# A change to a kernel

A Trainium2 kernel in Tile for eight cores. Each change is traced through the code before it is run; then its result is given, and at the end why.

## The inputs

From the reference program:

~~~python
kernel_name = 'mk_xattn_ffn_d1_seqx_r4_475a6a'
~~~

The reference program's inputs, by name, type and shape, before any split over the cores:

~~~text
x: bfloat16 [2, 512, 512]
ctx_2048: bfloat16 [2, 1024, 512]
L0_xattn_q_w: bfloat16 [512, 512]
L0_xattn_q_b: bfloat16 [512]
L0_xattn_k_w: bfloat16 [512, 512]
L0_xattn_k_b: bfloat16 [512]
L0_xattn_v_w: bfloat16 [512, 512]
L0_xattn_v_b: bfloat16 [512]
L0_xattn_k_img_w: bfloat16 [512, 512]
L0_xattn_k_img_b: bfloat16 [512]
L0_xattn_v_img_w: bfloat16 [512, 512]
L0_xattn_v_img_b: bfloat16 [512]
L0_xattn_o_w: bfloat16 [512, 512]
L0_xattn_o_b: bfloat16 [512]
L0_xattn_norm_q_w: bfloat16 [512]
L0_xattn_norm_k_w: bfloat16 [512]
L0_xattn_norm_k_img_w: bfloat16 [512]
L0_ffn_in_gamma: bfloat16 [512]
L0_ffn_in_beta: bfloat16 [512]
L0_ffn_agg_w: bfloat16 [512, 512]
L0_ffn_agg_b: bfloat16 [512]
L0_ffn_pn_gamma: bfloat16 [512]
L0_ffn_pn_beta: bfloat16 [512]
L0_ffn_d1_w: bfloat16 [512, 2048]
L0_ffn_d1_b: bfloat16 [2048]
L0_ffn_d2_w: bfloat16 [2048, 512]
L0_ffn_d2_b: bfloat16 [512]
L0_ffn_bc_w: bfloat16 [512, 512]
L0_ffn_bc_b: bfloat16 [512]
L0_ffn_gate_w: bfloat16 [512, 512]
L0_ffn_gate_b: bfloat16 [512]
L0_ffn_out_gamma: bfloat16 [512]
L0_ffn_out_beta: bfloat16 [512]
~~~

## The kernel

This version passes the check below.

~~~python
import math
import concourse.bass as bass
from concourse import mybir
from concourse.masks import make_identity
BF = mybir.dt.bfloat16
F32 = mybir.dt.float32
AF = mybir.ActivationFunctionType
ALU = mybir.AluOpType
AX = mybir.AxisListType
A8 = ("core_a", "core_b", "hbm")
A4 = ("core_b", "hbm")
def input_shard_spec():
    s = {"ctx_2048": ("core_a", None, None)}
    for n in ("q", "k", "v", "k_img", "v_img"):
        s[f"L0_xattn_{n}_w"] = (A4, None)
        s[f"L0_xattn_{n}_b"] = (A4,)
    for n in ("q", "k", "k_img"):
        s[f"L0_xattn_norm_{n}_w"] = (A4,)
    s["L0_ffn_d1_w"] = (None, A8)
    s["L0_ffn_d1_b"] = (A8,)
    s["L0_ffn_d2_w"] = (A8, None)
    return s
ERF_P = [-2.72614225801306e-10, 2.77068142495902e-08, -2.10102402082508e-06, -5.69250639462346e-05,
         -7.34990630326855e-04, -2.95459980854025e-03, -1.60960333262415e-02]
ERF_Q = [0.0, 0.0, -1.45660718464996e-05, -2.13374055278905e-04, -1.68282697438203e-03, -7.37332916720468e-03,
         -1.42647390514189e-02]
def kernel(tc, ins, outs):
    nc = tc.nc
    V, S, G, T = nc.vector, nc.scalar, nc.gpsimd, nc.tensor
    out = outs[0]
    X = lambda n: ins["L0_xattn_" + n]
    Fn = lambda n: ins["L0_ffn_" + n]
    with tc.sbuf_pool(name="sb", bufs=1) as sb, tc.psum_pool(name="psc", bufs=2) as psc, \
            tc.psum_pool(name="poz", bufs=1) as poz, tc.psum_pool(name="pm", bufs=2) as pm, tc.manual_schedule():
        _n = [0]
        def tl(shape, dt=F32, name=None):
            _n[0] += 1
            return sb.tile(shape, dt, name=(name or "t") + str(_n[0]))
        r_ss = tl([128, 8, 12], F32, "r_ss")
        r_al = tl([128, 8, 1], BF, "r_al")
        rst9 = [tl([128, 9, 8], F32, "rst9") for _ in range(4)]
        r_at = tl([128, 8, 64], BF, "r_at")
        r_fin = tl([128, 8, 512], BF, "r_fin")
        shared = [r_ss, r_al, r_at, r_fin]
        pm_i = [0]
        def bank(dt=F32):
            return pm.tile([128, 512 if dt == F32 else 1024], dt, name="m")
        with tc.collective(replica_groups=[list(range(8))], shared_outs=[t[:] for t in shared] + [t[:, 0:8, :] for t in rst9], sems=8) as cc:
            sems = list(cc.sems)
            ctx = tl([128, 8, 512], BF, "ctx")
            csrc = ins["ctx_2048"][0].rearrange("(t p) c -> p t c", p=128)
            wn = {}
            for n in ("k_img", "k", "q", "v_img", "v"):
                wn[n] = tl([128, 512], BF, "w" + n)
            vec = tl([45, 128], BF, "vec")
            row = lambda ap: ap.rearrange("(r f) -> r f", f=128)
            chunked = lambda ap: ap.rearrange("(t p) c -> p t c", p=128)
            one = lambda ap: ap.rearrange("(o f) -> o f", o=1)
            D = nc.sync.dma_start
            vecK = tl([5, 128], BF, "vecK")
            vecA = tl([2, 128], BF, "vecA")
            xs = tl([128, 4, 512], BF, "xs")
            qb = tl([1, 128], BF, "qb")
            bS = nc.sync.partition_id()
            xsrc = ins["x"][bass.ds(bS // 4, 1)].rearrange("o (t p) c -> p (o t) c", p=128)
            S.dma_start(out=wn["k_img"][:], in_=X("k_img_w")[:, :])
            S.dma_start(out=ctx[:, 0:2], in_=csrc[:, 0:2])
            D(out=xs[:, 0:2], in_=xsrc[:, 0:2])
            S.dma_start(out=wn["k"][:], in_=X("k_w")[:, :])
            D(out=xs[:, 2:4], in_=xsrc[:, 2:4])
            S.dma_start(out=ctx[:, 2:4], in_=csrc[:, 2:4])
            G.dma_start(out=vecA[0:1, :], in_=row(X("k_b")[:]))
            G.dma_start(out=vecA[1:2, :], in_=row(X("k_img_b")[:]))
            D(out=ctx[:, 4:6], in_=csrc[:, 4:6])
            D(out=ctx[:, 6:8], in_=csrc[:, 6:8])
            D(out=wn["q"][:], in_=X("q_w")[:, :])
            D(out=wn["v_img"][:], in_=X("v_img_w")[:, :])
            D(out=wn["v"][:], in_=X("v_w")[:, :])
            G.dma_start(out=qb[:], in_=one(X("q_b")[:]))
            for r, ap in enumerate((X("norm_q_w"), X("norm_k_w"), X("norm_k_img_w"), X("v_b"), X("v_img_b"))):
                G.dma_start(out=vecK[r:r + 1, :], in_=row(ap[:]))
            own = tl([128, 4, 512], BF, "own")
            D(out=own[:], in_=chunked(X("o_w")[:, :]))
            for r, ap in ((0, Fn("d1_b")), (2, Fn("in_gamma")), (6, Fn("in_beta")), (10, Fn("agg_b")), (14, Fn("pn_gamma")),
                          (18, Fn("pn_beta")), (22, Fn("d2_b")), (26, X("o_b"))):
                k = ap.shape[0] // 128
                D(out=vec[r:r + k, :], in_=row(ap[:]))
            for b in range(2):
                D(out=vec[30 + 4 * b:34 + 4 * b, :], in_=ins["x"][b, 511, :].rearrange("(c f) -> c f", f=128))
            aggw = tl([128, 4, 512], BF, "aggw")
            D(out=aggw[:], in_=chunked(Fn("agg_w")[:, :]))
            d1 = tl([128, 4, 256], BF, "d1")
            D(out=d1[:], in_=chunked(Fn("d1_w")[:, :]))
            d2 = tl([128, 2, 512], BF, "d2")
            D(out=d2[:], in_=chunked(Fn("d2_w")[:, :]))
            rows = tl([1, 3, 512], BF, "rows")
            for i, ap in enumerate((X("o_b"), Fn("bc_b"), Fn("gate_b"))):
                D(out=rows[:, i], in_=one(ap[:]))
            bcw = tl([128, 4, 512], BF, "bcw")
            D(out=bcw[:], in_=chunked(Fn("bc_w")[:, :]))
            gw = tl([128, 4, 512], BF, "gw")
            D(out=gw[:], in_=chunked(Fn("gate_w")[:, :]))
            xres = tl([128, 512], BF, "xres")
            for b in range(2):
                D(out=xres[64 * b:64 * b + 64, :], in_=ins["x"][b, bass.ds(bS * 64, 64), :])
            og = tl([128, 512], BF, "og")
            D(out=og[:], in_=one(Fn("out_gamma")[:]).broadcast_to([128, 512]))
            ob = tl([128, 512], BF, "ob")
            D(out=ob[:], in_=one(Fn("out_beta")[:]).broadcast_to([128, 512]))
            S.preload_act_table_set("natural_log_exp_and_others")
            ones = tl([128, 512], BF, "ones")
            V.memset(ones[:], 1.0)
            ident = tl([128, 128], BF, "ident")
            make_identity(nc, ident[:])
            bV = V.partition_id()
            sq2 = tl([128, 128], F32, "sq2")
            V.memset(sq2[:], math.sqrt(2.0) / 512.0)
            onesm = tl([128, 128], BF, "onesm")
            V.memset(onesm[:], 1.0)
            V.memset(onesm[0:1, :], 0.0)
            ind = tl([128, 4], F32, "ind")
            V.memset(ind[:], 0.0)
            for h in range(4):
                V.memset(ind[32 * h:32 * h + 32, h:h + 1], 1.0)
            eps = tl([128, 2], F32, "eps")
            V.memset(eps[:, 0:1], 1e-6)
            V.memset(eps[:, 1:2], 1e-5)
            mhalf = tl([128, 2], F32, "mhalf")
            V.memset(mhalf[:], -0.5)
            onef = tl([1, 128], F32, "onef")
            V.memset(onef[:], 1.0)
            ep4 = tl([1, 16], F32, "ep4")
            V.memset(ep4[:], 0.0)
            V.memset(ep4[0:1, 2:4], 2e-6)
            sD0 = tl([128, 4, 2, 7], F32, "sD0")
            V.memset(sD0[:], 0.0)
            sC = tl([128, 4, 2, 7], F32, "sC")
            for i, v in enumerate(ERF_P):
                V.memset(sC[:, :, 0, i:i + 1], v)
            for i, v in enumerate(ERF_Q):
                V.memset(sC[:, :, 1, i:i + 1], v)
            sel = tl([2, 128], BF, "sel")
            G.memset(sel[:], 1.0)
            G.affine_select(out=sel[:], in_=sel[:], pattern=[[1, 128]], compare_op=ALU.is_ge, fill=0.0, base=0, channel_multiplier=-64)
            G.affine_select(out=sel[:], in_=sel[:], pattern=[[-1, 128]], compare_op=ALU.is_ge, fill=0.0, base=63, channel_multiplier=64)
            wps = bank()
            for _ in range(7):
                T.matmul(wps[:], ones[:, 0:128], ones[:], start=True, stop=True)
            tb = [0]
            def tbank():
                tb[0] += 1
                k = tb[0] % 4
                if k == 1:
                    return poz.tile([128, 1024], BF, name="O")
                if k == 3:
                    return poz.tile([128, 1024], BF, name="Z")
                return bank(BF)
            cpy = {"v": V.tensor_copy, "s": S.copy}
            wT = {}
            def wtrans(n, e):
                ps = tbank()
                for c in range(4):
                    T.transpose(ps[:, 128 * c:128 * c + 128], wn[n][:, 128 * c:128 * c + 128], ident[:])
                wT[n] = tl([128, 4, 128], BF, "wT" + n)
                cpy[e](wT[n][:].rearrange("p a b -> p (a b)"), ps[:, 0:512])
            ctxT = tl([128, 4, 1024], BF, "ctxT")
            def ctrans(p):
                for half in range(2):
                    ps = tbank()
                    for ci in range(2):
                        for t in range(2):
                            c = 2 * half + ci
                            T.transpose(ps[:, 256 * ci + 128 * t:256 * ci + 128 * t + 128], ctx[:, 2 * p + t, 128 * c:128 * c + 128], ident[:])
                    cpy["vs"[half]](ctxT[:, 2 * half:2 * half + 2, 256 * p:256 * p + 256], ps[:, 0:512].rearrange("p (a b) -> p a b", a=2))
            kT = tl([128, 1024], BF, "kT")
            kq = tl([128, 1024], BF, "kq")
            xn = tl([128, 4, 512], BF, "xn")
            bst = tl([128, 4, 6], F32, "bst")
            mv = tl([128, 4, 2], F32, "mv")
            lnt = tl([128, 4], F32, "lnt")
            rx = tl([128, 4], F32, "rx")
            xT = tl([128, 4, 512], BF, "xT")
            def xstats(t0):
                for t in (t0, t0 + 1):
                    V.bn_stats(bst[:, t], xs[:, t])
                for t in (t0, t0 + 1):
                    V.bn_aggr(mv[:, t], bst[:, t])
            def xnorm(t0):
                S.activation(lnt[:, t0:t0 + 2], mv[:, t0:t0 + 2, 1], AF.Ln, bias=eps[:, 1:2])
                S.activation(rx[:, t0:t0 + 2], lnt[:, t0:t0 + 2], AF.Exp, scale=-0.5)
                for t, e in ((t0, V), (t0 + 1, V)):
                    e.tensor_scalar(xn[:, t], xs[:, t], mv[:, t, 0:1], rx[:, t:t + 1], op0=ALU.subtract, op1=ALU.mult)
            def kevac(pp, lo, hi, o, bi, sq=True):
                n = hi - lo
                V.tensor_scalar(kT[:, lo:hi], pp[:, o:o + n], colA[:, bi:bi + 1], None, op0=ALU.add)
                if sq:
                    S.activation(kq[:, lo:hi], kT[:, lo:hi], AF.Square)
            wtrans("k_img", "s")
            ctrans(0)
            wtrans("k", "s")
            psv = tbank()
            T.transpose(psv[:, 0:2], vecA[:], ident[0:2, 0:2])
            colA = tl([128, 2], F32, "colA")
            xstats(0)
            V.tensor_copy(colA[:], psv[:, 0:2])
            ctrans(1)
            psA = psc.tile([128, 1024], F32, name="sc")
            for c in range(4):
                T.matmul(psA[:, 0:257], wT["k_img"][:, c], ctxT[:, c, 0:257], start=c == 0, stop=c == 3)
            for c in range(4):
                T.matmul(psA[:, 512:767], wT["k"][:, c], ctxT[:, c, 257:512], start=c == 0, stop=c == 3)
            xstats(2)
            xnorm(0)
            ctrans(2)
            kevac(psA, 0, 257, 0, 1)
            kevac(psA, 257, 512, 512, 0)
            xnorm(2)
            ctrans(3)
            wtrans("q", "s")
            psB = psc.tile([128, 512], F32, name="sc")
            for c in range(4):
                T.matmul(psB[:], wT["k"][:, c], ctxT[:, c, 512:1024], start=c == 0, stop=c == 3)
            kevac(psB, 512, 1024, 0, 0)
            wtrans("v_img", "v")
            wtrans("v", "v")
            for c in range(4):
                ps = tbank()
                for t in range(4):
                    T.transpose(ps[:, 128 * t:128 * t + 128], xn[:, t, 128 * c:128 * c + 128], ident[:])
                cpy["sv"[c % 2]](xT[:, c], ps[:, 0:512])
            pss = bank()
            for t in range(8):
                T.matmul(pss[:, t:t + 1], kq[:, 128 * t:128 * t + 128], ones[:, 0:1], start=True, stop=True)
            psq = psc.tile([128, 512], F32, name="sc")
            ssl = tl([128, 12], F32, "ssl")
            junk = tl([128, 512], BF, "junk")
            for t in range(4):
                o = psq[:, 128 * t:128 + 128 * t]
                T.matmul(o, ones[0:1, 0:128], qb[:], start=True, stop=False)
                for c in range(4):
                    T.matmul(o, xT[:, c, 128 * t:128 * t + 128], wT["q"][:, c], start=False, stop=c == 3)
            for t in range(4):
                S.activation(junk[:, 128 * t:128 * t + 128], psq[:, 128 * t:128 + 128 * t], AF.Square, accum_out=ssl[:, 8 + t:9 + t])
            V.tensor_copy(ssl[:, 0:8], pss[:, 0:8])
            n1 = cc.remote_dma_broadcast_einops(r_ss[:], ssl[:], remote_sem=sems[0], repeat="R p f -> S p R f")
            vv = tl([128, 8, 128], BF, "vv")
            vim = tl([1, 128], BF, "vim")
            psV = [poz.tile([128, 512], F32, name="O"), poz.tile([128, 512], F32, name="Z")]
            for t in range(8):
                w = "v_img" if t < 2 else "v"
                for c in range(4):
                    T.matmul(psV[t // 4][:, 128 * (t % 4):128 * (t % 4) + 128], ctxT[:, c, 128 * t:128 * t + 128], wT[w][:, c], start=c == 0, stop=c == 3)
                if t == 3:
                    S.copy(vv[:, 0:4].rearrange("p a b -> p (a b)"), psV[0][:])
            psm = bank()
            for c in range(4):
                T.matmul(psm[0:1, 0:128], ctxT[:, c, 256:257], wT["v_img"][:, c], start=c == 0, stop=c == 3)
            V.memset(vv[0:1, 2, :], 0.0)
            V.tensor_copy(vim[:], psm[0:1, 0:128])
            S.copy(vv[:, 4:8].rearrange("p a b -> p (a b)"), psV[1][:])
            psv = bank(BF)
            T.transpose(psv[:, 0:5], vecK[:], ident[0:5, 0:5])
            colK = tl([128, 5], F32, "colK")
            V.tensor_copy(colK[:], psv[:, 0:5])
            wqk = tl([128, 2], F32, "wqk")
            for i in range(2):
                V.scalar_tensor_tensor(out=wqk[:, i:i + 1], in0=colK[:, 0:1], scalar=1.0 / math.sqrt(32.0), in1=colK[:, 1 + i:2 + i],
                                       op0=ALU.mult, op1=ALU.mult)
            vb = tl([128, 1], F32, "vb")
            V.tensor_tensor(vb[:], colK[:, 3:4], colK[:, 4:5], op=ALU.add)
            cc.wait_inc(sems[0], n1, acquire=[r_ss[:]])
            sst = tl([128, 12], F32, "sst")
            V.reduce_sum(sst[:], r_ss[:, bass.ds((bV // 4) * 4, 4), :].rearrange("p r t -> p t r"), axis=AX.X)
            rl = tl([128, 12], F32, "rl")
            rs = tl([128, 12], F32, "rs")
            S.activation(rl[:], sst[:], AF.Ln, scale=1.0 / 512.0, bias=eps[:, 0:1])
            S.activation(rs[:], rl[:], AF.Exp, scale=-0.5)
            qs = tl([128, 4, 128], BF, "qs")
            V.tensor_tensor(qs[:], psq[:].rearrange("p (t d) -> p t d", t=4), rs[:, 8:12].unsqueeze(2).broadcast_to([128, 4, 128]), op=ALU.mult)
            psT = tbank()
            for t in range(4):
                T.transpose(psT[:, 128 * t:128 * t + 128], qs[:, t], ident[:])
            qT = tl([128, 512], BF, "qT")
            qTi = tl([128, 512], BF, "qTi")
            V.tensor_scalar(qT[:], psT[:, 0:512], wqk[:, 0:1], None, op0=ALU.mult)
            S.mul(qTi[:], psT[:, 0:512], wqk[:, 1:2])
            psO = {}
            aT = {}
            P = {}
            def scores(t, hp):
                ps = psc.tile([128, 1024], F32, name="sc")
                T.matmul(ps[:, 0:256], ones[:, 0:128], ones[:, 0:256], start=True, stop=True)
                for i in range(2):
                    h = 2 * hp + i
                    T.matmul(ps[:, 512 * i:512 * i + 512], kT[32 * h:32 * h + 32, 128 * t:128 * t + 128],
                             (qTi if t < 2 else qT)[32 * h:32 * h + 32, :], start=True, stop=True, tile_position=(32 * h, 0))
                if t == 2:
                    for i in range(2):
                        h = 2 * hp + i
                        T.matmul(ps[0:1, 512 * i:512 * i + 512], kT[32 * h:32 * h + 32, 256:257],
                                 qTi[32 * h:32 * h + 32, :], start=True, stop=True, tile_position=(32 * h, 0))
                p = tl([128, 1024], BF, "P")
                P[t, hp] = p
                return ps, p
            def expo(t, ps, p):
                S.activation(p[:], ps[:], AF.Exp, scale=rs[:, t:t + 1])
            def av(t, a, first, last, zz):
                if first and zz == 0:
                    psO[a] = (poz.tile([128, 512], F32, name="O"), poz.tile([128, 512], F32, name="Z"))
                d = psO[a][zz]
                for h in range(4):
                    p = P[t, h // 2][:, 512 * (h % 2):512 * (h % 2) + 512]
                    hs = slice(32 * h, 32 * h + 32)
                    if t == 2 and a == 0:
                        l, rr = (ones[0:1, 0:32] if zz else vim[0:1, hs]), p[0:1, :]
                    elif zz:
                        l, rr = (onesm if t == 2 else ones)[:, 0:32], p
                    else:
                        l, rr = vv[:, t, hs], p
                    T.matmul(d[hs, :], l, rr, start=first, stop=last, tile_position=(0, 32 * h), skip_group_check=True)
            def norm(a):
                o, z = psO[a]
                lz = tl([128, 512], F32, "lz")
                S.activation(lz[:], z[:], AF.Ln)
                S.activation(lz[:], lz[:], AF.Exp, scale=-1.0)
                res = tl([128, 512], F32, "aT")
                V.tensor_tensor(res[:], o[:], lz[:], op=ALU.mult)
                aT[a] = res
            bc8 = lambda a: a.unsqueeze(1).broadcast_to([128, 4, 2])
            gcol = lambda i: cols[:, i:i + 4].unsqueeze(2).broadcast_to([128, 4, 2])
            sqt = [tl([128, 4, 2, 2], F32, "sqt") for _ in range(2)]
            cols = tl([128, 45], F32, "cols")
            oT = tl([128, 4, 512], BF, "oT")
            cs = tl([128, 2], F32, "cs")
            b1 = tl([128, 2], F32, "b1")
            bcs = tl([2, 512], BF, "bcs")
            rsq2 = math.sqrt(0.5)
            def fin_stats(sq, e_mm=True):
                V.scalar_tensor_tensor(out=sq[:, :, 1, :], in0=sq[:, :, 0, :], scalar=math.sqrt(2.0), in1=sq[:, :, 0, :], op0=ALU.mult, op1=ALU.mult)
            def stat_mm(sq):
                ps = bank()
                T.matmul(ps[:, 0:16], onef[:], ep4[:], start=True, stop=False)
                T.matmul(ps[:, 0:16], sq2[:], sq[:].rearrange("p c k b -> p (c k b)"), start=False, stop=True)
                return ps
            def var_of(ps):
                m4 = tl([128, 4], F32, "m4")
                var = tl([128, 2], F32, "var")
                V.reduce_sum(m4[:], ps[:, 0:16].rearrange("p (c k) -> p k c", c=4), axis=AX.X)
                for b in range(2):
                    V.scalar_tensor_tensor(out=var[:, b:b + 1], in0=m4[:, b:b + 1], scalar=m4[:, b:b + 1], in1=m4[:, 2 + b:3 + b],
                                           op0=ALU.mult, op1=ALU.subtract, reverse1=True)
                return m4, var
            def chain():
                qbd = tl([128, 4], BF, "qbd")
                V.tensor_scalar(qbd[:], ind[:], qT[:, 511:512], None, op0=ALU.mult)
                qbi = tl([128, 4], BF, "qbi")
                V.tensor_scalar(qbi[:], ind[:], qTi[:, 511:512], None, op0=ALU.mult)
                psl = bank()
                for t in range(2, 8):
                    T.matmul(psl[:, 4 * t:4 * t + 4], kT[:, 128 * t:128 * t + 128], qbd[:], start=True, stop=True)
                for t in range(2):
                    T.matmul(psl[:, 4 * t:4 * t + 4], kT[:, 128 * t:128 * t + 128], qbi[:], start=True, stop=True)
                T.matmul(psl[0:1, 8:12], kT[:, 256:257], qbi[:], start=True, stop=True)
                sl = tl([128, 8, 4], F32, "sl")
                V.tensor_tensor(sl[:], psl[:, 0:32].rearrange("p (t h) -> p t h", h=4), rs[:, 0:8].unsqueeze(2).broadcast_to([128, 8, 4]), op=ALU.mult)
                pl = tl([128, 8, 4], BF, "pl")
                S.activation(pl[:], sl[:], AF.Exp)
                yield 0.0
                psa = bank()
                seqs = {0: [(0, 0), (1, 0), (2, 1)], 1: [(2, 2), (3, 0), (4, 0), (5, 0), (6, 0), (7, 0)]}
                for z in (1, 0):
                    for a in range(2):
                        ts = seqs[a]
                        for i, (t, m) in enumerate(ts):
                            st, sp = i == 0, i == len(ts) - 1
                            o = psa[:, 8 * z + 4 * a:8 * z + 4 * a + 4]
                            if m == 1:
                                T.matmul(o, ones[0:1, 0:128] if z else vim[:], pl[0:1, t, :], start=st, stop=sp)
                            else:
                                T.matmul(o, (onesm[:] if m == 2 else ones[:, 0:128]) if z else vv[:, t, :], pl[:, t, :], start=st, stop=sp)
                rz = tl([128, 2, 4], F32, "rz")
                rzf = rz[:].rearrange("p a h -> p (a h)")
                V.reciprocal(rzf, psa[:, 8:16])
                V.tensor_tensor(rz[:], rz[:], ind[:].unsqueeze(1).broadcast_to([128, 2, 4]), op=ALU.mult)
                V.tensor_tensor(rzf, psa[:, 0:8], rzf, op=ALU.mult)
                al0 = tl([128, 1], F32, "al0")
                V.reduce_sum(al0[:], rzf, axis=AX.X)
                al = tl([128, 1], BF, "al")
                V.tensor_tensor(al[:], al0[:], vb[:], op=ALU.add)
                n2 = cc.remote_dma_broadcast_einops(r_al[:], al[:], remote_sem=sems[1], repeat="R p f -> S p R f")
                yield 0.2
                for c in range(4):
                    ps = bank(BF)
                    for t in range(4):
                        T.transpose(ps[:, 128 * t:128 * t + 128], own[:, t, 128 * c:128 * c + 128], ident[:])
                    V.tensor_copy(oT[:, c], ps[:, 0:512])
                psv = bank(BF)
                T.transpose(psv[:, 0:38], vec[0:38, :], ident[0:38, 0:38])
                V.tensor_copy(cols[:, 0:38], psv[:, 0:38])
                base = tl([128, 4, 2], F32, "base")
                V.tensor_tensor(base[:], cols[:, 30:38].rearrange("p (b c) -> p c b", c=4), gcol(26), op=ALU.add)
                yield 1.2
                cc.wait_inc(sems[1], n2, acquire=[r_al[:]])
                ps = bank()
                for oc in range(4):
                    for j in range(4):
                        T.matmul(ps[:, 2 * oc:2 * oc + 2], oT[:, j, 128 * oc:128 * oc + 128],
                                 r_al[:].rearrange("p (b j) o -> p j (b o)", j=4)[:, j, :], start=j == 0, stop=j == 3)
                sq = sqt[0]
                V.tensor_tensor(sq[:, :, 0, :], ps[:, 0:8].rearrange("p (c b) -> p c b", b=2), base[:], op=ALU.add)
                fin_stats(sq)
                yield 0.8
                ps = stat_mm(sq)
                m4, var = var_of(ps)
                w = tl([128, 2], F32, "w")
                V.tensor_scalar(w[:], var[:], 0.5 * (1 + 1e-6), 1e-11 - 1e-6 * (1 + 1e-6), op0=ALU.mult, op1=ALU.add)
                V.tensor_scalar(w[:], w[:], 1e-11, None, op0=ALU.max)
                r = tl([128, 2], F32, "r")
                G.tensor_tensor(r[:], w[:], mhalf[:], op=ALU.pow)
                m = tl([128, 2], F32, "m")
                V.tensor_scalar(m[:], m4[:, 0:2], rsq2, None, op0=ALU.mult)
                y = tl([128, 4, 2], F32, "y")
                V.tensor_tensor(y[:], sq[:, :, 0, :], bc8(m[:]), op=ALU.subtract)
                V.tensor_tensor(y[:], y[:], gcol(2), op=ALU.mult)
                yb = tl([128, 4, 2], BF, "yb")
                V.tensor_tensor(y[:], y[:], bc8(r[:]), op=ALU.mult)
                V.tensor_tensor(yb[:], y[:], gcol(6), op=ALU.add)
                gb = tl([128, 4, 2], BF, "gb")
                V.tensor_copy(gb[:], cols[:, 14:22].rearrange("p (g c) -> p c g", c=4))
                yield 2.6
                pf = bank()
                for hc in range(2):
                    for c in range(4):
                        T.matmul(pf[:, 2 * hc:2 * hc + 2], d1[:, c, 128 * hc:128 * hc + 128], gb[:, c, :], start=c == 0, stop=c == 3)
                ps = bank()
                for oc in range(4):
                    for c in range(4):
                        T.matmul(ps[:, 2 * oc:2 * oc + 2], aggw[:, c, 128 * oc:128 * oc + 128], yb[:, c, :], start=c == 0, stop=c == 3)
                V.tensor_scalar(cs[:], pf[:, 0:4].rearrange("p (h g) -> p g h", g=2)[:, 0], rsq2, None, op0=ALU.mult)
                V.tensor_tensor(b1[:], pf[:, 0:4].rearrange("p (h g) -> p g h", g=2)[:, 1], cols[:, 0:2], op=ALU.add)
                V.tensor_scalar(b1[:], b1[:], rsq2, None, op0=ALU.mult)
                sq = sqt[1]
                V.tensor_tensor(sq[:, :, 0, :], ps[:, 0:8].rearrange("p (c b) -> p c b", b=2), gcol(10), op=ALU.add)
                for s in range(4):
                    tg = tl([128, 4, 2], BF, "tg")
                    fin_stats(sq)
                    V.tensor_tensor(tg[:], sq[:, :, 0, :], gcol(14), op=ALU.mult)
                    yield 0.9 if s == 0 else 0.5
                    ps = stat_mm(sq)
                    pd = bank()
                    for hc in range(2):
                        for c in range(4):
                            T.matmul(pd[:, 2 * hc:2 * hc + 2], d1[:, c, 128 * hc:128 * hc + 128], tg[:, c, :], start=c == 0, stop=c == 3)
                    m4, var = var_of(ps)
                    r = tl([128, 2], F32, "r")
                    G.tensor_tensor(r[:], var[:], mhalf[:], op=ALU.pow)
                    pd3 = pd[:, 0:4].rearrange("p (h b) -> p h b", b=2)
                    pre = tl([128, 2, 2], F32, "pre")
                    for b in range(2):
                        V.scalar_tensor_tensor(out=pre[:, :, b], in0=cs[:], scalar=m4[:, b:b + 1], in1=pd3[:, :, b],
                                               op0=ALU.mult, op1=ALU.subtract, reverse1=True)
                    nxt = rst9[s]
                    V.tensor_tensor(nxt[:, 8, :].rearrange("p (c b) -> p c b", b=2), sq[:, :, 0, :], gcol(22), op=ALU.add)
                    zs = tl([128, 2, 2], F32, "zs")
                    for b in range(2):
                        V.scalar_tensor_tensor(out=zs[:, :, b], in0=pre[:, :, b], scalar=r[:, b:b + 1], in1=b1[:], op0=ALU.mult, op1=ALU.add)
                    zf = zs[:].rearrange("p h b -> p (h b)")
                    zc = tl([128, 4], F32, "zc")
                    V.tensor_scalar(zc[:], zf, 4.0, -4.0, op0=ALU.min, op1=ALU.max)
                    zcb = zc[:].unsqueeze(2).unsqueeze(3).broadcast_to([128, 4, 2, 6])
                    V.tensor_tensor(sD0[:, :, :, 1:7], zcb, zcb, op=ALU.mult)
                    zh = tl([128, 4], F32, "zh")
                    V.tensor_scalar(zh[:], zf, rsq2, None, op0=ALU.mult)
                    pq = tl([128, 4, 2, 7], F32, "pq")
                    fl = lambda a: a.rearrange("p a b c -> p (a b c)")
                    V.tensor_tensor_scan(fl(pq[:]), fl(sD0[:]), fl(sC[:]), 0.0, op0=ALU.mult, op1=ALU.add)
                    rq = tl([128, 4], F32, "rq")
                    V.reciprocal(rq[:], pq[:, :, 1, 6])
                    u = tl([128, 4], F32, "u")
                    V.tensor_tensor(u[:], zc[:], pq[:, :, 0, 6], op=ALU.mult)
                    V.tensor_tensor(u[:], u[:], rq[:], op=ALU.mult)
                    gl = tl([128, 2, 2], BF, "gl")
                    V.scalar_tensor_tensor(out=gl[:].rearrange("p h b -> p (h b)"), in0=u[:], scalar=1.0, in1=zh[:], op0=ALU.add, op1=ALU.mult)
                    yield 3.4
                    ps = bank()
                    for oc in range(4):
                        for hc in range(2):
                            T.matmul(ps[:, 2 * oc:2 * oc + 2], d2[:, hc, 128 * oc:128 * oc + 128], gl[:, hc, :], start=hc == 0, stop=hc == 1)
                    o = tl([128, 8], F32, "po")
                    V.tensor_copy(o[:], ps[:, 0:8])
                    n = cc.remote_dma_broadcast_einops(nxt[:, 0:8, :], o[:], remote_sem=sems[2 + s], repeat="R p f -> S p R f")
                    yield 1.6
                    cc.wait_inc(sems[2 + s], n, acquire=[nxt[:]])
                    sq = sqt[s % 2]
                    V.reduce_sum(sq[:, :, 0, :], nxt[:].rearrange("p r (c b) -> p c b r", b=2), axis=AX.X)
                thb = tl([128, 4, 2], BF, "thb")
                V.tensor_copy(thb[:], sq[:, :, 0, :])
                yield 0.4
                ps = bank()
                T.matmul(ps[0:2, :], ones[0:1, 0:2], rows[:, 1], start=True, stop=False)
                for c in range(4):
                    T.matmul(ps[0:2, :], thb[:, c, :], bcw[:, c], start=False, stop=c == 3)
                V.tensor_copy(bcs[:], ps[0:2, :])
            def rowstats(src, e):
                st = tl([128, 6], F32, "st")
                V.bn_stats(st[:], src)
                m = tl([128, 2], F32, "m")
                V.bn_aggr(m[:], st[:])
                r = tl([128, 1], F32, "r")
                V.tensor_scalar(r[:], m[:, 1:2], e, None, op0=ALU.add)
                r2 = tl([128, 1], F32, "r")
                G.tensor_tensor(r2[:], r[:], mhalf[:, 0:1], op=ALU.pow)
                return m, r2
            ep = {}
            def bulk():
                units = [(t, hp) for t in (3, 4, 5, 6, 7, 2, 0, 1) for hp in range(2)]
                pend = []
                for (t, hp) in units:
                    ps, p = scores(t, hp)
                    expo(t, ps, p)
                    if pend:
                        pend.pop(0)()
                    if hp == 1:
                        if t == 2:
                            def f1(z):
                                av(2, 1, False, True, z)
                            def f2():
                                f1(1)
                                norm(1)
                            pend += [lambda: f1(0), f2]
                            pend += [lambda: (av(2, 0, True, False, 0), av(2, 0, True, False, 1))]
                        elif t < 2:
                            pend += [lambda t=t: av(t, 0, False, t == 1, 0), lambda t=t: av(t, 0, False, t == 1, 1)]
                        else:
                            pend += [lambda t=t: av(t, 1, t == 3, False, 0), lambda t=t: av(t, 1, t == 3, False, 1)]
                    yield 1.05
                for f in pend:
                    f()
                norm(0)
                S.preload_act_table_set("sigmoid_and_others")
                V.tensor_tensor(aT[0][:], aT[0][:], aT[1][:], op=ALU.add)
                at = tl([128, 512], BF, "at")
                V.tensor_scalar(at[:], aT[0][:], vb[:], None, op0=ALU.add)
                n7 = cc.remote_dma_broadcast_einops(r_at[:], at[:].rearrange("p (s f) -> p s f", s=8), remote_sem=sems[6], rearrange="R p S f -> S p R f")
                x1 = psc.tile([128, 512], F32, name="sc")
                ep["x1"] = x1
                for b in range(2):
                    T.matmul(x1[64 * b:64 * b + 64, :], ident[:, 64 * b:64 * b + 64], xres[:], start=True, stop=False,
                             tile_position=(0, 64 * b), skip_group_check=True)
                for b in range(2):
                    T.matmul(x1[64 * b:64 * b + 64, :], ones[0:1, 0:64], rows[:, 0], start=False, stop=False,
                             tile_position=(0, 64 * b), skip_group_check=True)
                yield 3.5
                cc.wait_inc(sems[6], n7, acquire=[r_at[:]])
                for j in range(4):
                    for b in range(2):
                        T.matmul(x1[64 * b:64 * b + 64, :], r_at[:, 4 * b + j, :], oT[:, j], start=False, stop=j == 3,
                                 tile_position=(0, 64 * b), skip_group_check=True)
                m, r = rowstats(x1[:], 1e-5)
                y = tl([128, 512], BF, "y")
                V.tensor_scalar(y[:], x1[:], m[:, 0:1], r[:], op0=ALU.subtract, op1=ALU.mult)
                ep["y"] = y
                yield 3.5
                ps = poz.tile([128, 1024], BF, name="O")
                for c in range(4):
                    T.transpose(ps[:, 128 * c:128 * c + 128], y[:, 128 * c:128 * c + 128], ident[:])
                yT = tl([128, 4, 128], BF, "yT")
                S.copy(yT[:].rearrange("p a b -> p (a b)"), ps[:, 0:512])
                yield 1.0
                pg = poz.tile([128, 512], F32, name="Z")
                T.matmul(pg[:], ones[0:1, 0:128], rows[:, 2], start=True, stop=False)
                for c in range(4):
                    T.matmul(pg[:], yT[:, c], gw[:, c], start=False, stop=c == 3)
                gt = tl([128, 512], F32, "gt")
                S.activation(gt[:], pg[:], AF.Sigmoid)
                ep["gt"] = gt
            ga, gb_ = chain(), bulk()
            ta, tb_ = 0.0, 0.6
            ea = eb = False
            while not (ea and eb):
                if not ea and (eb or ta <= tb_):
                    try:
                        ta += next(ga)
                    except StopIteration:
                        ea = True
                else:
                    try:
                        tb_ += next(gb_)
                    except StopIteration:
                        eb = True
            x1, y, gt = ep["x1"], ep["y"], ep["gt"]
            pb = psc.tile([128, 512], F32, name="sc")
            T.matmul(pb[:], sel[:], bcs[:], start=True, stop=True)
            V.tensor_tensor(gt[:], gt[:], pb[:], op=ALU.mult)
            V.tensor_tensor(gt[:], gt[:], y[:], op=ALU.add)
            m, r = rowstats(gt[:], 1e-6)
            V.tensor_scalar(gt[:], gt[:], m[:, 0:1], r[:], op0=ALU.subtract, op1=ALU.mult)
            V.tensor_tensor(gt[:], gt[:], og[:], op=ALU.mult)
            V.tensor_tensor(gt[:], gt[:], ob[:], op=ALU.add)
            fin = tl([128, 512], BF, "fin")
            V.tensor_tensor(fin[:], gt[:], x1[:], op=ALU.add)
            n8 = cc.remote_dma_broadcast_einops(r_fin[:], fin[:], remote_sem=sems[7], repeat="R p f -> S p R f")
            cc.wait_inc(sems[7], n8, acquire=[r_fin[:]])
        for b in range(2):
            (nc.sync if b else S).dma_start(out=out[b].rearrange("(r p) f -> p r f", p=64), in_=r_fin[64 * b:64 * b + 64])
~~~

## The check

Each version is built for the chip and then run in the instruction-level simulator with its race detector on. The run must end, and the outputs must be finite and agree with the reference within bounds. A version can fail by a data race, a semaphore race, a deadlock, NaN or inf, wrong values, a read of memory that it has not written, or a refusal by the build. The simulator fills memory that was never written with NaN and refuses most reads of bytes that still belong to an earlier tile. Tile gives a tile its slot at its first write; tiles of one tag take their slots in the order in which the code first writes them, while other ready work may be reordered; a deadlock over slots is found when the kernel is built.

## Change 1, to the kernel above

~~~diff
--- before.py
+++ after.py
@@ -57,6 +57,8 @@
             chunked = lambda ap: ap.rearrange("(t p) c -> p t c", p=128)
             one = lambda ap: ap.rearrange("(o f) -> o f", o=1)
             D = nc.sync.dma_start
+            ident = tl([128, 128], BF, "ident")
+            make_identity(nc, ident[:])
             vecK = tl([5, 128], BF, "vecK")
             vecA = tl([2, 128], BF, "vecA")
             xs = tl([128, 4, 512], BF, "xs")
@@ -69,6 +71,7 @@
             S.dma_start(out=wn["k"][:], in_=X("k_w")[:, :])
             D(out=xs[:, 2:4], in_=xsrc[:, 2:4])
             S.dma_start(out=ctx[:, 2:4], in_=csrc[:, 2:4])
+            S.preload_act_table_set("natural_log_exp_and_others")
             G.dma_start(out=vecA[0:1, :], in_=row(X("k_b")[:]))
             G.dma_start(out=vecA[1:2, :], in_=row(X("k_img_b")[:]))
             D(out=ctx[:, 4:6], in_=csrc[:, 4:6])
@@ -107,11 +110,8 @@
             D(out=og[:], in_=one(Fn("out_gamma")[:]).broadcast_to([128, 512]))
             ob = tl([128, 512], BF, "ob")
             D(out=ob[:], in_=one(Fn("out_beta")[:]).broadcast_to([128, 512]))
-            S.preload_act_table_set("natural_log_exp_and_others")
             ones = tl([128, 512], BF, "ones")
             V.memset(ones[:], 1.0)
-            ident = tl([128, 128], BF, "ident")
-            make_identity(nc, ident[:])
             bV = V.partition_id()
             sq2 = tl([128, 128], F32, "sq2")
             V.memset(sq2[:], math.sqrt(2.0) / 512.0)
@@ -195,40 +195,63 @@
                 V.tensor_scalar(kT[:, lo:hi], pp[:, o:o + n], colA[:, bi:bi + 1], None, op0=ALU.add)
                 if sq:
                     S.activation(kq[:, lo:hi], kT[:, lo:hi], AF.Square)
+            vv = tl([128, 8, 128], BF, "vv")
+            vim = tl([1, 128], BF, "vim")
+            psV = []
+            def vproj(hf):
+                psV.append(psc.tile([128, 512], F32, name="sc"))
+                for t in range(4 * hf, 4 * hf + 4):
+                    w = "v_img" if t < 2 else "v"
+                    for c in range(4):
+                        T.matmul(psV[hf][:, 128 * (t % 4):128 * (t % 4) + 128], ctxT[:, c, 128 * t:128 * t + 128], wT[w][:, c], start=c == 0, stop=c == 3)
             wtrans("k_img", "s")
             ctrans(0)
             wtrans("k", "s")
             psv = tbank()
             T.transpose(psv[:, 0:2], vecA[:], ident[0:2, 0:2])
             colA = tl([128, 2], F32, "colA")
-            xstats(0)
             V.tensor_copy(colA[:], psv[:, 0:2])
             ctrans(1)
+            xstats(0)
             psA = psc.tile([128, 1024], F32, name="sc")
             for c in range(4):
                 T.matmul(psA[:, 0:257], wT["k_img"][:, c], ctxT[:, c, 0:257], start=c == 0, stop=c == 3)
             for c in range(4):
                 T.matmul(psA[:, 512:767], wT["k"][:, c], ctxT[:, c, 257:512], start=c == 0, stop=c == 3)
+            kevac(psA, 0, 257, 0, 1, False)
+            kevac(psA, 257, 512, 512, 0, False)
+            wtrans("v_img", "s")
+            wtrans("v", "s")
+            ctrans(2)
+            ctrans(3)
+            xnorm(0)
+            vproj(0)
+            S.activation(kq[:, 0:512], kT[:, 0:512], AF.Square)
             xstats(2)
-            xnorm(0)
-            ctrans(2)
-            kevac(psA, 0, 257, 0, 1)
-            kevac(psA, 257, 512, 512, 0)
-            xnorm(2)
-            ctrans(3)
-            wtrans("q", "s")
-            psB = psc.tile([128, 512], F32, name="sc")
+            psB = poz.tile([128, 512], F32, name="O")
             for c in range(4):
                 T.matmul(psB[:], wT["k"][:, c], ctxT[:, c, 512:1024], start=c == 0, stop=c == 3)
-            kevac(psB, 512, 1024, 0, 0)
-            wtrans("v_img", "v")
-            wtrans("v", "v")
+            V.tensor_scalar(kT[:, 512:1024], psB[:], colA[:, 0:1], None, op0=ALU.add)
+            S.copy(vv[:, 0:4].rearrange("p a b -> p (a b)"), psV[0][:])
+            wtrans("q", "v")
+            vproj(1)
+            xnorm(2)
+            S.activation(kq[:, 512:1024], kT[:, 512:1024], AF.Square)
+            psm = bank()
+            for c in range(4):
+                T.matmul(psm[0:1, 0:128], ctxT[:, c, 256:257], wT["v_img"][:, c], start=c == 0, stop=c == 3)
+            psv = bank(BF)
+            T.transpose(psv[:, 0:5], vecK[:], ident[0:5, 0:5])
+            V.tensor_copy(vim[:], psm[0:1, 0:128])
+            colK = tl([128, 5], F32, "colK")
+            V.tensor_copy(colK[:], psv[:, 0:5])
+            S.copy(vv[:, 4:8].rearrange("p a b -> p (a b)"), psV[1][:])
             for c in range(4):
                 ps = tbank()
                 for t in range(4):
                     T.transpose(ps[:, 128 * t:128 * t + 128], xn[:, t, 128 * c:128 * c + 128], ident[:])
-                cpy["sv"[c % 2]](xT[:, c], ps[:, 0:512])
-            pss = bank()
+                cpy["vs"[c % 2]](xT[:, c], ps[:, 0:512])
+            pss = psc.tile([128, 16], F32, name="sc")
             for t in range(8):
                 T.matmul(pss[:, t:t + 1], kq[:, 128 * t:128 * t + 128], ones[:, 0:1], start=True, stop=True)
             psq = psc.tile([128, 512], F32, name="sc")
@@ -243,31 +266,19 @@
                 S.activation(junk[:, 128 * t:128 * t + 128], psq[:, 128 * t:128 + 128 * t], AF.Square, accum_out=ssl[:, 8 + t:9 + t])
             V.tensor_copy(ssl[:, 0:8], pss[:, 0:8])
             n1 = cc.remote_dma_broadcast_einops(r_ss[:], ssl[:], remote_sem=sems[0], repeat="R p f -> S p R f")
-            vv = tl([128, 8, 128], BF, "vv")
-            vim = tl([1, 128], BF, "vim")
-            psV = [poz.tile([128, 512], F32, name="O"), poz.tile([128, 512], F32, name="Z")]
-            for t in range(8):
-                w = "v_img" if t < 2 else "v"
-                for c in range(4):
-                    T.matmul(psV[t // 4][:, 128 * (t % 4):128 * (t % 4) + 128], ctxT[:, c, 128 * t:128 * t + 128], wT[w][:, c], start=c == 0, stop=c == 3)
-                if t == 3:
-                    S.copy(vv[:, 0:4].rearrange("p a b -> p (a b)"), psV[0][:])
-            psm = bank()
-            for c in range(4):
-                T.matmul(psm[0:1, 0:128], ctxT[:, c, 256:257], wT["v_img"][:, c], start=c == 0, stop=c == 3)
             V.memset(vv[0:1, 2, :], 0.0)
-            V.tensor_copy(vim[:], psm[0:1, 0:128])
-            S.copy(vv[:, 4:8].rearrange("p a b -> p (a b)"), psV[1][:])
-            psv = bank(BF)
-            T.transpose(psv[:, 0:5], vecK[:], ident[0:5, 0:5])
-            colK = tl([128, 5], F32, "colK")
-            V.tensor_copy(colK[:], psv[:, 0:5])
             wqk = tl([128, 2], F32, "wqk")
             for i in range(2):
                 V.scalar_tensor_tensor(out=wqk[:, i:i + 1], in0=colK[:, 0:1], scalar=1.0 / math.sqrt(32.0), in1=colK[:, 1 + i:2 + i],
                                        op0=ALU.mult, op1=ALU.mult)
             vb = tl([128, 1], F32, "vb")
             V.tensor_tensor(vb[:], colK[:, 3:4], colK[:, 4:5], op=ALU.add)
+            oT = tl([128, 4, 512], BF, "oT")
+            for c in range(4):
+                ps = tbank()
+                for t in range(4):
+                    T.transpose(ps[:, 128 * t:128 * t + 128], own[:, t, 128 * c:128 * c + 128], ident[:])
+                cpy["vs"[c % 2]](oT[:, c], ps[:, 0:512])
             cc.wait_inc(sems[0], n1, acquire=[r_ss[:]])
             sst = tl([128, 12], F32, "sst")
             V.reduce_sum(sst[:], r_ss[:, bass.ds((bV // 4) * 4, 4), :].rearrange("p r t -> p t r"), axis=AX.X)
@@ -330,7 +341,6 @@
             gcol = lambda i: cols[:, i:i + 4].unsqueeze(2).broadcast_to([128, 4, 2])
             sqt = [tl([128, 4, 2, 2], F32, "sqt") for _ in range(2)]
             cols = tl([128, 45], F32, "cols")
-            oT = tl([128, 4, 512], BF, "oT")
             cs = tl([128, 2], F32, "cs")
             b1 = tl([128, 2], F32, "b1")
             bcs = tl([2, 512], BF, "bcs")
@@ -389,11 +399,6 @@
                 V.tensor_tensor(al[:], al0[:], vb[:], op=ALU.add)
                 n2 = cc.remote_dma_broadcast_einops(r_al[:], al[:], remote_sem=sems[1], repeat="R p f -> S p R f")
                 yield 0.2
-                for c in range(4):
-                    ps = bank(BF)
-                    for t in range(4):
-                        T.transpose(ps[:, 128 * t:128 * t + 128], own[:, t, 128 * c:128 * c + 128], ident[:])
-                    V.tensor_copy(oT[:, c], ps[:, 0:512])
                 psv = bank(BF)
                 T.transpose(psv[:, 0:38], vec[0:38, :], ident[0:38, 0:38])
                 V.tensor_copy(cols[:, 0:38], psv[:, 0:38])
~~~

### Trace

1. Hunks in order.
 - `ident` and `make_identity` move ahead of the loads.
 - `S.preload_act_table_set("natural_log_exp_and_others")` moves up into the run of ScalarE DMA issues, and the old lines go.
 - `vv`, `vim`, list `psV` and helper `vproj` (two `sc` tiles) are defined early.
 - The K/V/Q front end is reordered: `kevac` with `sq=False`, separate Squares, `psB` moved from tag `sc` to tag `O`, and `psm`, `psv` (`m`) and `colK` moved earlier.
 - `pss` moves from `m` to `sc` as `[128, 16]`, and the `xT` copy engines swap.
 - The old V block is removed.
 - The `oT` transposes move from `chain()` to before the wait on `sems[0]`, through `tbank()`.

2. Hoisted names. Does anything read `ident` before it is written, or read a name that has gone? `make_identity` now precedes every transpose, and `ident` is allocated once. `ones` is still memset before `wps`. `eps` is memset before `xnorm(0)`. The table preload still precedes the first ScalarE compute, `wtrans("k_img", "s")`, and the only instructions ahead of it on that queue are DMA issues. Both moves are in order.

3. PSUM budget. `sc`: the largest tile is `[128,1024]` F32, two banks, times 2 slots, making four. `O` and `Z`: one each. `m`: two. Total is eight, as before. `[128,16]` F32 is smaller than the `sc` slot, so the size does not grow.

4. `tbank` counted by hand (1→O, 2→m, 3→Z, 0→m).
 - `k_img` 1 O; `ctrans(0)` 2 m, 3 Z; `k` 4 m; `psv` 5 O; `ctrans(1)` 6 m, 7 Z.
 - `v_img` 8 m; `v` 9 O; `ctrans(2)` 10 m, 11 Z; `ctrans(3)` 12 m, 13 O.
 - Then `psB` takes O directly; `q` 14 m; `psm` m; `psv` m.
 - `xT`: 15 Z, 16 m, 17 O, 18 m. `oT`: 19 Z, 20 m, 21 O, 22 m. `psT`: 23 Z.
 Could a tile be first written while its predecessor in the slot still has a later reader? Tile 13 is evacuated by the `cpy["vs"[half]]` line in `ctrans` before `psB`. `psB` is read only by `V.tensor_scalar(kT[:, 512:1024], psB[:], ...)`, ahead of tile 17. Tile 19 is copied into `oT` before `psT`. Every predecessor's last reader is written first, so no slot cycle arises on O or Z.

5. Tag `m` around the two direct banks. `psm` follows 12 and 14, both already copied. `psm` and `psv` are alive together, which is two of two slots. The next user is tile 16, after `V.tensor_copy(vim[:], psm...)` and `V.tensor_copy(colK[:], psv...)`. Two slots suffice.

6. Tag `sc`: #1 `psA`, #2 `psV[0]`, #3 `psV[1]`, #4 `pss`, #5 `psq`, #6 first score.
 - #3 needs `psA` or `psV[0]` freed: both `kevac` calls and the copy `S.copy(vv[:, 0:4]..., psV[0][:])` stand before `vproj(1)`.
 - #4 and #5 need both V tiles: the second copy, from `psV[1][:]`, stands before the `xT` loop.
 - #6 needs `pss`, whose only reader `V.tensor_copy(ssl[:, 0:8], pss[:, 0:8])` comes before. `psq` lives to `qs`, also before any score.
 The later order of scores, `x1` and `pb` is unchanged. The removed `oT` lines in `chain()` used only `m`, and the yields are untouched, so the interleaving of the two generators is the same. No cycle on `sc` either.

7. Accumulation flags. The Trainium skill's PSUM page says a `first_mm` clears bits for the whole bank × quadrant. In `vproj(0)`, t=0 writes columns 0:128 with c=0 starting and c=3 stopping; t=1 starts on 128:256 only after that group ended; t=3 is the last. No open group has its bits cleared, and finished data stay. `pss` has eight one-matmul groups in columns 0..7, and only 0:8 is read. `psB` is one group over the whole bank. Each is sound.

8. Operands of `vproj`. `vproj(0)` reads `ctxT` columns 0..511 (from `ctrans(0)`, `ctrans(1)`) and `wT["v_img"]`, `wT["v"]`; all are written above. `vproj(1)`, t=4..7, reads 512..1023, written by `ctrans(2)` and `ctrans(3)`. `psV.append` on call 0 then 1 gives indices 0 and 1, matching `psV[hf]`. `psm` reads column 256 with `wT["v_img"]`: present.

9. K path. `kevac(psA, 0, 257, 0, 1, False)` binds o=0, bi=1, sq=False; the second writes 257:512 from 512:767, the 255 columns written. `psB` covers 512:1024 with `colA[:, 0:1]`, the `k_b` row, equal to the old bi=0. Is `kq` fully written before `pss`? Squares cover 0:512 after both evacuations, and 512:1024 after the `psB` evacuation. Complete. `colA` is copied before the first `kevac`.

10. Normalised x. `xstats(0)` precedes `xnorm(0)`, and `xstats(2)` precedes `xnorm(2)`; the slices of `bst`, `mv`, `lnt` and `rx` are disjoint between the pairs. All four `xn` tiles exist before the `xT` loop, and `wT["q"]` before `psq`.

11. The masked V row. `V.memset(vv[0:1, 2, :], 0.0)` must land after the ScalarE copy into `vv[:, 0:4]`. The copy is still traced earlier, so the write-after-write is ordered by the tracked tile history; the first `av(2, ...)` and `chain()` reads come later. The value is zero as intended. `vim` is written before use.

12. `oT`. `own` is loaded by the sync DMA in the prologue, long before. All four c chunks go through VectorE or ScalarE, both of which may read PSUM. Readers are `chain()` after `sems[1]` and `bulk()` after `sems[6]`; both find the name in the enclosing function, and the second `tl` is deleted. The block sits between the send on `sems[0]` and its wait, touches no shared tile, and depends only on local loads, so no core can hold up another for ever. No semaphore count changes.

13. Names left behind. `chain()` still assigns its own `psv` and `ps`. `colK`, `wqk` and `vb` follow `colK`'s new position. `cols` and `sqt` keep their place. SBUF holds the same set of tiles, so its space does not grow. The arithmetic and rounding match the earlier order: same operands, same dtypes, with only evacuating engines changed.

14. Weighing. No fault was found on slots, bits, coverage or the exchange. The riskiest new access is `psB` in the shared `O` bank, between `ctrans(3)` and the `xT` loop; it is closed by `V.tensor_scalar(kT[:, 512:1024], psB[:], ...)` standing before tile 17. Next is `pss` in `sc`, closed by the `ssl` copy. The forecast is that the version will pass.

Verdict before the run: it passes the check (chance of passing: 90 in 100).

### Result

The version passed the check.

## Why change 1 passed

A near version deadlocked:

~~~text
concourse.bass_interp.DeadlockException: Deadlock detected!
Tile m_426 (needed by I-427, InstMatmult from kernel.py::249) is waiting for a slot of tag 'm' (without tag= or offset=, a tile's tag is its name) of pool 'pm' (bufs=2); all of that tag's slots are held by m_412, m_417.
If the tiles on a line above must be live at the same time, raise bufs= for their tag or give some of them another tag.
Core 0, ins I-428, InstMatmult from kernel.py::249 deadlocked waiting for instruction I-427, InstMatmult from kernel.py::249 to start in instruction I-428
[cut]
~~~

From that version to this one:

~~~diff
--- before.py
+++ after.py
@@ -243,4 +243,7 @@
             psv = bank(BF)
             T.transpose(psv[:, 0:5], vecK[:], ident[0:5, 0:5])
+            V.tensor_copy(vim[:], psm[0:1, 0:128])
+            colK = tl([128, 5], F32, "colK")
+            V.tensor_copy(colK[:], psv[:, 0:5])
             S.copy(vv[:, 4:8].rearrange("p a b -> p (a b)"), psV[1][:])
             for c in range(4):
@@ -265,7 +268,4 @@
             n1 = cc.remote_dma_broadcast_einops(r_ss[:], ssl[:], remote_sem=sems[0], repeat="R p f -> S p R f")
             V.memset(vv[0:1, 2, :], 0.0)
-            V.tensor_copy(vim[:], psm[0:1, 0:128])
-            colK = tl([128, 5], F32, "colK")
-            V.tensor_copy(colK[:], psv[:, 0:5])
             wqk = tl([128, 2], F32, "wqk")
             for i in range(2):
~~~

The easiest place to break is tag `m`, which has two slots (`bufs=2`). The change opens `psm` and `psv` there together, just before the `xT` loop. That loop calls `tbank()`: counts 15, 16, 17 and 18 give `Z`, `m`, `O` and `m`, so its second trip needs an `m` slot. Here `V.tensor_copy(vim[:], psm[0:1, 0:128])` and `V.tensor_copy(colK[:], psv[:, 0:5])` stand before the loop, so both slots can be freed by work that does not depend on the loop.

The near version put those two copies after the send on `sems[0]`. The message says `m_426` waits while `m_412` and `m_417` hold every slot. It does not give variable names: likely they are count 16, `psm` and `psv`. By hunk position its quoted line is the `T.transpose` of the loop.

The copies then stood behind `V.tensor_copy(ssl[:, 0:8], pss[:, 0:8])`, which needs `pss` matmuls issued on TensorE after the blocked transpose. That closes the cycle. The deciding rule is the slot count in the code and in the message: a slot's readers must not depend on the tile waiting for it. On `O` and `sc`, the evacuation of `psB` and the copies of `psV` likewise precede the next claimants.

The trace in hindsight. The forecast was right. Step 5 decided it: it found `psm` and `psv` "alive together, which is two of two slots" and named both copies ahead of tile 16, the order the near version lacked. The recount of step 4 agrees, from count 1 (`O`) to count 23 (`Z`), as do the eight banks of step 3 and the 255 columns of step 9. Step 14 ranked `psB` and `pss` as the riskiest accesses and passed over the `m` pair, the one place with a recorded deadlock beside it. The pass settles the slot order, the values and the races in the simulator; a run on the chip is not run.

To carry over. When PSUM tiles of a two-slot tag are opened ahead of a loop that draws from the same tag through a rotating helper, count the helper by hand and check that the evacuation of at least one of the tiles does not depend on the loop's first claim, by data or by the engine order that `tc.manual_schedule()` fixes.
